# A change to a kernel

A Trainium2 kernel in raw Bass. Each change is traced through the code before it is run; then its result is given, and at the end why.

## The inputs

From the reference program:

~~~python
kernel_name = 'mk_flamingo_gated_d1_seqx_r8_1a69ce'
~~~

The reference program's inputs, by name, type and shape:

~~~text
x: float32 [128, 64, 128]
ctx_768: float32 [128, 64, 96]
g_xattn: float32 [1]
g_ffn: float32 [1]
L0_xattn_g_x: float32 [128]
L0_xattn_b_x: float32 [128]
L0_xattn_g_c: float32 [96]
L0_xattn_b_c: float32 [96]
L0_xattn_Wq: float32 [128, 1024]
L0_xattn_Wk: float32 [96, 1024]
L0_xattn_Wv: float32 [96, 1024]
L0_xattn_Wo: float32 [1024, 128]
L0_ffn_router_w: float32 [128, 14]
L0_ffn_w1: float32 [14, 128, 256]
L0_ffn_b1: float32 [14, 256]
L0_ffn_w2: float32 [14, 256, 128]
L0_ffn_b2: float32 [14, 128]
~~~

## The kernel

This version passes the check below. Parts that the changes do not touch are left out, as marked.

~~~python
from contextlib import ExitStack
import concourse.bass as bass
from concourse import mybir
F32 = mybir.dt.float32
F32R = mybir.dt.float32r
BF16 = mybir.dt.bfloat16
I32 = mybir.dt.int32
ALU = mybir.AluOpType
ACT = mybir.ActivationFunctionType
AX = mybir.AxisListType
P = 128
SEQ = 64
DH = 64
EPS = 1e-5
SCALE = float(DH) ** -0.5
RSQRT_SEED = float(0x5F3759DF)
NEWTON = 3
LOOP_FROM, LOOP_TO = 2, 14
RING = 8
def gated_block_kernel(nc, x, ctx768, g_xattn, g_ffn, g_x, b_x, g_c, b_c, Wq, Wk, Wv, Wo,
                       router_w, w1, b1, w2, b2, out):
    B, N, D = x.shape
    C = ctx768.shape[2]
    INNER = Wq.shape[1]
    H = INNER // DH
    M8 = INNER // P
    HG = H // 4
    E, _, F = w1.shape
    FK = F // P
    TOK = B * N
    GT = 2 * P
    GROUPS = TOK // GT
    PAIRS = TOK // P
    REGION = TOK + P
    ROW = D + D + 2
    TILES = -(-(TOK // P + E - 1) // RING) * RING
    assert N == SEQ and D == P and GROUPS == 2 * (LOOP_TO + 2)
    rows_dram = nc.dram_tensor("rows_by_expert", [E * REGION + P, ROW], F32, kind="Internal").ap()
# ... lines 39 to 41 left out
    with ExitStack() as stack:
        def sb(name, shape, dt=F32):
            return stack.enter_context(nc.sbuf_tensor(name, shape, dt))
        def psum(name, shape):
            return stack.enter_context(nc.psum_tensor(name, shape, F32))
        def sem(name):
            return stack.enter_context(nc.semaphore(name))
# ... lines 49 to 60 left out
        before = sb("before", [P, P], BF16)
# ... lines 62 to 74 left out
        QT, KT = sb("QT", [P, 2, M8, GT]), sb("KT", [P, 2, M8, GT])
        V = sb("V", [P, 2, 2, INNER])
# ... lines 77 to 107 left out
        HALF = M8 * GT
# ... lines 109 to 125 left out
        psM = psum("psM", [P, 512])
# ... lines 127 to 146 left out
        s_oproj, s_aT = sem("s_oproj"), sem("s_aT")
# ... lines 148 to 150 left out
        s_logit, s_lmax, s_dl, s_el = sem("s_logit"), sem("s_lmax"), sem("s_dl"), sem("s_el")
# ... lines 152 to 163 left out
        NEWT = 3 + 3 * NEWTON + 1
        N_SMALL = 10 * 16
        class Plan:
            def __init__(self, u, k, tail=False):
                self.k, self.j = k, k // 2
                self.odd = k % 2 == 1
                self.g = 2 * u + k // 2
                self.s = 4 * u + k
                self.u = u
                self.fixed = isinstance(u, int)
            def group(self, lag):
                g = self.g - lag
                if self.fixed and not 0 <= g < GROUPS:
                    return None
                return g
            def pair(self, lag):
                s = self.s - lag
                if self.fixed and not 0 <= s < PAIRS:
                    return None
                return s
            def par(self, lag=0):
                return (self.j - lag) % 2
            def uses(self, lag):
                return self.u + (self.j - lag - self.par(lag)) // 2 + 1
        STEPS_U = GROUPS // 2 + 2
        def run(eng, step):
            for u in range(LOOP_FROM):
                for k in range(4):
                    step(Plan(u, k))
            with eng.Fori(LOOP_FROM, LOOP_TO) as u:
                for k in range(4):
                    step(Plan(u, k))
            for u in range(LOOP_TO, STEPS_U):
                for k in range(4):
                    step(Plan(u, k))
        def ffn_run(eng, ffn):
            for t in range(RING):
                ffn(t, 0, t, [t - n >= 0 for n in range(4)])
            with eng.Fori(1, TILES // RING) as v:
                for i in range(RING):
                    ffn(v * RING + i, v, i, [True] * 4)
            for i in range(3):
                ffn(TILES + i, TILES // RING, i, [i - n < 0 for n in range(4)])
        block = stack.enter_context(nc.Block())
        @block.sync
        def _(sp):
            def load_in(g, par, used):
                sp.dma_start(x_in[:, par, :, :], x_t[g]).then_inc(s_in[par], 16)
                sp.dma_start(c_in[:, par, :, :], c_t[g]).then_inc(s_in[par], 16)
# ... lines 213 to 225 left out
            def step(p):
                if p.odd:
                    return
                ahead, now = p.group(-4), p.group(0)
                a = sp.snap(ahead) if ahead is not None and not p.fixed else ahead
                b = sp.snap(now) if now is not None and not p.fixed else now
                if ahead is not None:
                    sp.wait_ge(s_zm, 2 * (p.g + 3))
                    load_in(a, p.par(), 0)
                if now is not None:
                    if not (p.fixed and p.g < 2):
                        sp.wait_ge(s_x2, p.g - 1)
                    sp.dma_start(x_res[:, p.par(), :, :], x_t[b]).then_inc(s_res[p.par()], 16)
# ... lines 239 to 253 left out
            def load_rows(t, i, trips):
                r = sp.value_load(row_tab[0:1, bass.ds(t, 1)], min_val=0, max_val=E * REGION)
                if not (isinstance(t, int) and t < RING):
                    sp.wait_ge(f_scat[i], 16 * trips)
                sp.dma_start(tile_rows[i], rows_dram[bass.ds(r, P), :]).then_inc(f_load[i], 16)
# ... lines 259 to 264 left out
        def _(pool):
# ... lines 266 to 287 left out
            def norm_in(p):
                g = p.group(-2)
                if g is None:
                    return
# ... lines 292 to 304 left out
            def norm_x2(p):
                g = p.group(2)
                if g is None:
                    return
                par = p.par()
                n2 = rows[:, par, :, D:2 * D]
                pool.wait_ge(s_newton, NEWT * (p.g + 3))
                pool.tensor_tensor(n2, rows[:, par, :, 0:D], rstd[:, 4:6].unsqueeze(2).to_broadcast([P, 2, D]),
                                   ALU.mult).then_inc(s_n2m, 1)
                pool.wait_ge(s_n2m, p.g - 1)
                pool.tensor_tensor(n2, n2, shift[:, 4:6].unsqueeze(2).to_broadcast([P, 2, D]),
                                   ALU.add).then_inc(s_n2, 1)
            def split_in(p):
                g = p.group(-2)
                if g is None:
                    return
# ... lines 321 to 329 left out
            def send(p):
                g = p.group(3)
                if g is None:
                    return
# ... lines 334 to 345 left out
            def step(p):
                if p.odd:
                    split_in(p)
                    send(p)
                else:
                    norm_in(p)
                    norm_x2(p)
# ... lines 353 to 357 left out
            def send_out(t, i, trips):
                pool.wait_ge(f_out, t + 1)
                pool.sem_inc(f_send, 1)
                pool.indirect_dma_start(out_rows, bass.IndirectOffsetOnAxis(tile_rows[i][:, ROW - 1:ROW].bitcast(I32), 0),
                                        tile_out[i], None, bounds_check=TOK - 1, oob_is_err=False).then_inc(f_scat[i], 16)
            with pool.Fori(0, TILES // RING) as v:
                for i in range(RING):
                    send_out(v * RING + i, i, v)
            for i in range(RING):
                pool.wait_ge(f_scat[i], 16 * (TILES // RING))
        @block.scalar
        def _(act):
            small = ((gx_col[:, :], g_x.rearrange("(p a) -> p a", a=1)), (bx_col[:, :], b_x.rearrange("(p a) -> p a", a=1)),
                     (gc_col[:, :], g_c.rearrange("(p a) -> p a", a=1)), (bc_col[:, :], b_c.rearrange("(p a) -> p a", a=1)),
                     (gates[:, 0:1], g_xattn.rearrange("(p a) -> p a", a=1).to_broadcast([P, 1])),
                     (gates[:, 1:2], g_ffn.rearrange("(p a) -> p a", a=1).to_broadcast([P, 1])),
                     (rw_sb[:, :], router_w))
            for dst, src in small:
                act.dma_start(dst, src).then_inc(s_small, 16)
            act.wait_ge(s_small, 16 * len(small))
            act.activation(tanhs[:, :], gates[:, :], ACT.Tanh).then_inc(s_tanh, 1)
            def weight_high(i, dst, raw):
                act.activation(dst, raw, ACT.Copy).then_inc(s_wh, 1)
            def prep(p):
                if p.group(-2) is None:
                    return
                act.wait_ge(s_prep, p.g + 3)
                if not (p.fixed and p.g < -1):
                    act.wait_ge(s_lo, 2 * (p.g + 2))
                act.activation(xf[:, :], psM[:, 0:GT], ACT.Identity, bias=bx_col[:, :], scale=gx_col[:, :]).then_inc(s_xf, 1)
                act.activation(cf[:, :], psM[0:C, GT:2 * GT], ACT.Identity, bias=bc_col[:, :], scale=gc_col[:, :]).then_inc(s_xf, 1)
            def job(p, n):
                if p.group(-1) is None:
                    return
                par = p.par(-1)
                act.wait_ge(s_job, 12 * (p.g + 1) + n + 1)
                if n < 4:
                    dst = QT[:, par, 2 * n:2 * n + 2, :].rearrange("p m t -> p (m t)")
                elif n == 4 or 7 <= n <= 9:
                    m = 0 if n == 4 else n - 6
                    dst = KT[:, par, 2 * m:2 * m + 2, :].rearrange("p m t -> p (m t)")
                else:
                    pr, half = (0, n - 5) if n < 7 else (1, n - 10)
                    dst = V[:, par, pr, 512 * half:512 * half + 512]
                act.activation(dst, psJ[n % 2][:, :], ACT.Copy).then_inc(s_jobev, 1)
            def values_high(p):
                s = p.pair(2)
                if s is None:
                    return
                act.wait_ge(s_pv, p.s - 1)
                dst = OT_h[:, :, (p.k % 2) * P:(p.k % 2 + 1) * P].rearrange("p m (b q) -> p b m q", b=2)
                act.activation(dst, psO[:, :].rearrange("p (b m q) -> p b m q", b=2, m=M8), ACT.Copy).then_inc(s_oh, 1)
            def probs_out(p, half):
                if p.pair(1) is None:
                    return
                act.wait_ge(s_pt, 2 * (p.s - 1) + half + 1)
                act.activation(PTs[:, half, :], psT[:, :], ACT.Copy).then_inc(s_ptev, 1)
            def expo(p):
                if p.pair(0) is None:
                    return
                act.wait_ge(s_sub, p.s + 1)
                act.activation(probs[:, p.k % 2, :, :], probs[:, p.k % 2, :, :], ACT.Exp, scale=SCALE).then_inc(s_exp, 1)
            def attn_out(p):
                if p.group(1) is None:
                    return
                act.wait_ge(s_oproj, p.g)
                act.activation(aT[:, :], psM[:, 0:GT], ACT.Copy, scale=tanhs[:, 0:1]).then_inc(s_aT, 1)
            def norm_T(p):
                if p.group(2) is None:
                    return
                act.wait_ge(s_postb, p.g - 1)
                act.activation(n2T[:, :], psM[:, 0:GT], ACT.Copy).then_inc(s_n2T, 1)
            def route_exp(p):
                if p.group(3) is None:
                    return
                act.wait_ge(s_dl, p.g - 2)
                act.activation(el[:, :, :], dl[:, :, :], ACT.Exp).then_inc(s_el, 1)
            def step(p):
                if p.odd:
                    job(p, 7)
                    expo(p)
                    job(p, 8)
                    job(p, 9)
                    values_high(p)
                    job(p, 10)
                    prep(p)
                    probs_out(p, 0)
                    job(p, 11)
                    probs_out(p, 1)
                    norm_T(p)
                    attn_out(p)
                else:
                    job(p, 0)
                    job(p, 1)
                    expo(p)
                    job(p, 2)
                    values_high(p)
                    job(p, 3)
                    probs_out(p, 0)
                    job(p, 4)
                    job(p, 5)
                    probs_out(p, 1)
                    job(p, 6)
                    route_exp(p)
            for i, (dst, raw) in enumerate(((Wq_h[:, :], raw_q), (Wk_h[:, :], raw_k), (Wv_h[:, :], raw_v),
                                            (Wo_h[:, :, :].rearrange("p m d -> p (m d)"), raw_o))):
                if i == 0:
                    act.wait_ge(s_raw, 64)
                weight_high(i, dst, raw)
            for g in (-2, -1):
                prep(Plan(-1, 2 * (g + 2)))
            for n in range(12):
                job(Plan(-1, 2), n)
            run(act, step)
            def ffn(t, v, i, on):
                if on[0]:
                    act.wait_ge(f_t1, t + 1)
                    act.activation(n2_T[i % 2], psJ[i % 2][:, 0:P], ACT.Copy).then_inc(f_t1ev, 1)
                if on[1]:
                    act.wait_ge(f_pre, t)
                    act.activation(hid[(i - 1) % 2], pre[(i - 1) % 2], ACT.Gelu).then_inc(f_gelu, 1)
                if on[2]:
                    act.wait_ge(f_t2, t - 1)
                    act.activation(hid_T[i % 2], psS[:, 512 * (i % 2):512 * (i % 2) + F], ACT.Copy).then_inc(f_t2ev, 1)
            ffn_run(act, ffn)
        @block.tensor
        def _(pe):
            misc = [None]
            def misc_free():
                if misc[0] is not None:
                    pe.wait_ge(*misc[0])
            def split3(outs, w_h, w_l, r_h, r_l):
                return [lambda: pe.matmul(outs, w_h, r_h, start=True, stop=False),
                        lambda: pe.matmul(outs, w_h, r_l, start=False, stop=False),
                        lambda: pe.matmul(outs, w_l, r_h, start=False, stop=True)]
            def prep(p):
                if p.group(-2) is None:
                    return
                misc_free()
                pe.wait_ge(s_z, 2 * (p.g + 3))
                for t in range(2):
                    pe.transpose(psM[:, P * t:P * t + P], zx[:, t, :], ident[:, :])
                for t in range(2):
                    last = pe.transpose(psM[0:C, GT + P * t:GT + P * t + P], zc[:, t, :], ident[:, :])
                last.then_inc(s_prep, 1)
                misc[0] = (s_xf, 2 * (p.g + 3))
            def job(p, n, half=None, ahead=None):
                if p.group(-1) is None:
                    if ahead:
                        ahead()
                    return
                par = p.par(-1)
                bank = psJ[n % 2]
                if half != 1:
                    if n == 0:
                        pe.wait_ge(s_lo, 2 * (p.g + 2))
                    if not (p.fixed and 12 * (p.g + 1) + n < 2):
                        pe.wait_ge(s_jobev, 12 * (p.g + 1) + n - 1)
                if n < 5 or 7 <= n <= 9:
                    w_h, w_l, r_h, r_l = (Wq_h, Wq_l, XT_h, XT_l) if n < 4 else (Wk_h, Wk_l, CT_h, CT_l)
                    m0 = 2 * n if n < 4 else 0 if n == 4 else 2 * (n - 6)
                    products = []
                    for i in range(2):
                        cols = slice((m0 + i) * P, (m0 + i + 1) * P)
                        products += split3(bank[:, GT * i:GT * i + GT], w_h[:, cols], w_l[:, cols], r_h[:, par, :], r_l[:, par, :])
                    middle = 3
                else:
                    pr, h = (0, n - 5) if n < 7 else (1, n - 10)
                    tok, cols = slice(pr * P, pr * P + P), slice(512 * h, 512 * h + 512)
                    products = split3(bank[:, :], CT_h[:, par, tok], CT_l[:, par, tok], Wv_h[:, cols], Wv_l[:, cols])
                    middle = 2
                products = {None: products, 0: products[:middle], 1: products[middle:]}[half]
                for product in products[:-1]:
                    product()
                if ahead:
                    ahead()
                last = products[-1]()
                if half != 0:
                    last.then_inc(s_job, 1)
            def scores(p, part_of_4):
                if p.pair(0) is None:
                    return
                tok = (p.k % 2) * P
                for g in range(HG // 4 * part_of_4, HG // 4 * (part_of_4 + 1)):
                    for b in range(2):
                        for c in range(2):
                            for r in range(2):
                                part = slice(64 * r, 64 * r + 64)
                                m = 2 * g + c
                                col = 512 * r + (2 * g + b) * SEQ
                                cols = slice(tok + SEQ * b, tok + SEQ * b + SEQ)
                                last = pe.matmul(psS[64 * c:64 * c + 64, col:col + SEQ],
                                                 QT[part, p.par(), m, cols], KT[part, p.par(), m, cols],
                                                 start=True, stop=True)
                if part_of_4 == 3:
                    last.then_inc(s_qk, 1)
            def value_sums(p, part_of_4):
                if p.pair(2) is None:
                    return
                for m in range(M8 // 4 * part_of_4, M8 // 4 * (part_of_4 + 1)):
                    for h in range(2):
                        for b in range(2):
                            part = slice(64 * b, 64 * b + 64)
                            head = 2 * m + h
                            col = 512 * b + m * SEQ
                            last = pe.matmul(psO[64 * h:64 * h + 64, col:col + SEQ],
                                             V[part, p.par(1), p.k % 2, head * DH:head * DH + DH],
                                             PTs[part, h, m * SEQ:(m + 1) * SEQ],
                                             start=True, stop=True)
                if part_of_4 == 3:
                    last.then_inc(s_pv, 1)
            def scores_ready(p):
                s = p.s + 1
                if p.fixed and s >= PAIRS:
                    return
                if not (p.fixed and s < 1):
                    pe.wait_ge(s_sub, s)
                if p.odd:
                    pe.wait_ge(s_jobev, 12 * (p.g + 1) + 10)
            def sums_ready(p):
                if p.pair(2) is None:
                    return
                pe.wait_ge(s_ptev, 2 * (p.s - 1))
                if not (p.fixed and p.s < 3):
                    pe.wait_ge(s_ol, p.s - 2)
            def probs_T(p, half):
                if p.pair(1) is None:
                    return
                if half == 0:
                    pe.wait_ge(s_norm, p.s)
                if not (p.fixed and 2 * (p.s - 1) + half < 1):
                    pe.wait_ge(s_ptev, 2 * (p.s - 1) + half)
                for g in range(HG):
                    src = probs[:, (p.k - 1) % 2, 8 * half + 2 * g:8 * half + 2 * g + 2, :].rearrange("p b k -> p (b k)")
                    last = pe.transpose(psT[:, P * g:P * g + P], src, ident[:, :])
                last.then_inc(s_pt, 1)
            def out_proj(p, ahead):
                if p.group(1) is None:
                    ahead()
                    return
                misc_free()
                pe.wait_ge(s_oh, 2 * p.g)
                for m in range(M8):
                    pe.matmul(psM[:, 0:GT], Wo_h[:, m, :], OT_h[:, m, :], start=(m == 0), stop=False)
                    pe.matmul(psM[:, 0:GT], Wo_l[:, m, :], OT_h[:, m, :], start=False, stop=False)
                pe.wait_ge(s_ol, 2 * p.g)
                for m in range(M8):
                    if m == M8 - 1:
                        ahead()
                    last = pe.matmul(psM[:, 0:GT], Wo_h[:, m, :], OT_l[:, m, :], start=False, stop=(m == M8 - 1))
                last.then_inc(s_oproj, 1)
                misc[0] = (s_aT, p.g)
            def post_a(p):
                if p.group(2) is None:
                    return
                pe.wait_ge(s_aT, p.g - 1)
                for t in range(2):
                    last = pe.transpose(psM[:, P * t:P * t + P], aT[:, P * t:P * t + P], ident[:, :])
                last.then_inc(s_posta, 1)
                misc[0] = (s_x2, p.g - 1)
            def post_b(p):
                if p.group(2) is None:
                    return
                misc_free()
                pe.wait_ge(s_n2, p.g - 1)
                for t in range(2):
                    last = pe.transpose(psM[:, P * t:P * t + P], rows[:, p.par(), t, D:2 * D], ident[:, :])
                last.then_inc(s_postb, 1)
                misc[0] = (s_n2T, p.g - 1)
            def router(p):
                if p.group(3) is None:
                    return
                misc_free()
                pe.wait_ge(s_n2T, p.g - 2)
                for t in range(2):
                    last = pe.matmul(psM[:, E * t:E * t + E], n2T[:, P * t:P * t + P], rw_sb[:, :], start=True, stop=True)
                last.then_inc(s_logit, 1)
                misc[0] = (s_dl, p.g - 2)
            def rank(p):
                if p.group(3) is None:
                    return
                misc_free()
                pe.wait_ge(s_hot, p.g - 2)
                pe.matmul(psM[:, 0:E], before[:, :], onehot[:, 0, :], start=True, stop=True)
                pe.matmul(psM[:, E:2 * E], ones_b[:, :], onehot[:, 0, :], start=True, stop=False)
                pe.matmul(psM[:, E:2 * E], before[:, :], onehot[:, 1, :], start=False, stop=True)
                pe.matmul(psM[:, 2 * E:3 * E], ones_b[:, :], onehot[:, 0, :], start=True, stop=False)
                pe.matmul(psM[:, 2 * E:3 * E], ones_b[:, :], onehot[:, 1, :], start=False, stop=True).then_inc(s_rank, 1)
                misc[0] = (s_ranked, p.g - 2)
            def step(p):
                if p.k == 0:
                    misc[0] = (s_aT, p.g - 1) if p.group(2) is not None else misc[0]
                if p.odd:
                    scores(p, 0)
                    job(p, 7, 0)
                    scores(p, 1)
                    job(p, 7, 1)
                    scores(p, 2)
                    job(p, 8, 0)
                    scores(p, 3)
                    job(p, 8, 1, lambda: sums_ready(p))
                    value_sums(p, 0)
                    job(p, 9, 0)
                    value_sums(p, 1)
                    job(p, 9, 1)
                    value_sums(p, 2)
                    job(p, 10, 0)
                    value_sums(p, 3)
                    job(p, 10, 1)
                    prep(p)
                    probs_T(p, 0)
                    job(p, 11, 0)
                    rank(p)
                    job(p, 11, 1)
                    probs_T(p, 1)
                    post_b(p)
                    out_proj(p, lambda: scores_ready(p))
                else:
                    scores(p, 0)
                    job(p, 0, 0)
                    scores(p, 1)
                    job(p, 0, 1)
                    scores(p, 2)
                    job(p, 1, 0)
                    scores(p, 3)
                    job(p, 1, 1, lambda: sums_ready(p))
                    value_sums(p, 0)
                    job(p, 2, 0)
                    value_sums(p, 1)
                    job(p, 2, 1)
                    value_sums(p, 2)
                    job(p, 3, 0)
                    value_sums(p, 3)
                    job(p, 3, 1)
                    post_a(p)
                    probs_T(p, 0)
                    job(p, 4)
                    job(p, 5, 0)
                    router(p)
                    job(p, 5, 1)
                    probs_T(p, 1)
                    job(p, 6, ahead=lambda: scores_ready(p))
            pe.wait_ge(s_cc, 2)
            prep(Plan(-1, 0))
            prep(Plan(-1, 2))
            pe.wait_ge(s_wl, 4)
            for n in range(12):
                job(Plan(-1, 2), n)
            pe.wait_ge(s_jobev, 10)
            run(pe, step)
            def ffn(t, v, i, on):
                if on[0]:
                    if not (isinstance(t, int) and t < 2):
                        pe.wait_ge(f_t1ev, t - 1)
                    pe.wait_ge(f_load[i], 16 * (v + 1))
                    pe.transpose(psJ[i % 2][:, 0:P], tile_rows[i][:, D:2 * D], ident[:, :]).then_inc(f_t1, 1)
                if on[1]:
                    at = pe.value_load(f_tab[0:1, bass.ds(t - 1, 1)], min_val=0, max_val=(E - 1) * F)
                    bank = (psM, psT)[(i - 1) % 2]
                    pe.wait_ge(f_t1ev, t)
                    if not (isinstance(t, int) and t < 3):
                        pe.wait_ge(f_pre, t - 2)
                    pe.matmul(bank[:, 0:F], n2_T[(i - 1) % 2], w1_sb[:, bass.ds(at, F)], start=True, stop=True).then_inc(f_w1, 1)
                if on[2]:
                    pe.wait_ge(f_gelu, t - 1)
                    if not (isinstance(t, int) and t < 4):
                        pe.wait_ge(f_t2ev, t - 3)
                    for k in range(FK):
                        last = pe.transpose(psS[:, 512 * (i % 2) + P * k:512 * (i % 2) + P * k + P],
                                            hid[i % 2][:, P * k:P * k + P], ident[:, :])
                    last.then_inc(f_t2, 1)
                if on[3]:
                    at = pe.value_load(f_tab[0:1, bass.ds(t - 3, 1)], min_val=0, max_val=(E - 1) * F)
                    o = 512 * ((i - 3) % 2)
                    pe.wait_ge(f_t2ev, t - 2)
                    if not (isinstance(t, int) and t < 5):
                        pe.wait_ge(f_sum, t - 4)
                    for k in range(FK):
                        last = pe.matmul(psO[:, o:o + D], hid_T[(i - 1) % 2][:, P * k:P * k + P],
                                         w2_sb[:, bass.ds(at + k * D, D)], start=(k == 0), stop=(k == FK - 1))
                    last.then_inc(f_w2, 1)
            pe.wait_ge(s_ffn, 32)
            pe.wait_ge(s_tab, 13)
            ffn_run(pe, ffn)
        @block.vector
        def _(dve):
            def stats_in(p):
                if p.group(-2) is None:
                    return
                par = p.par()
                dve.wait_ge(s_in[par], 32 * p.uses(-2))
                if not (p.fixed and p.g < -1):
                    dve.wait_ge(s_agg, 4 * (p.g + 2))
                for t in range(2):
                    dve.bn_stats(bn6[:, t, :], x_in[:, par, t, :]).then_inc(s_stat, 1)
                for t in range(2):
                    dve.bn_stats(bn6[:, 2 + t, :], c_in[:, par, t, :]).then_inc(s_stat, 1)
            def stats_in_done(p):
                if p.group(-2) is not None:
                    dve.wait_ge(s_stat, 4 * (p.g + 3))
                    if not (p.fixed and p.g < -1):
                        dve.wait_ge(s_newton, NEWT * (p.g + 2))
            def means_in(p):
                if p.group(-2) is None:
                    return
                for t in range(4):
                    dve.bn_aggr(mv[:, t, :], bn6[:, t, :]).then_inc(s_agg, 1)
            def roots(p):
                if p.group(-2) is None and p.group(2) is None:
                    return
                n = NEWT * (p.g + 2)
                if p.group(-2) is not None:
                    dve.wait_ge(s_agg, 4 * (p.g + 3))
                if p.group(2) is not None:
                    dve.wait_ge(s_agg2, 2 * (p.g - 1))
                dve.tensor_tensor(nw[:, :], mv[:, :, 1], var_mul[:, :], ALU.mult).then_inc(s_newton, 1)
                dve.wait_ge(s_newton, n + 1)
                dve.tensor_tensor(nw[:, :], nw[:, :], var_add[:, :], ALU.add).then_inc(s_newton, 1)
                dve.wait_ge(s_newton, n + 2)
                if not (p.fixed and p.g < -1):
                    if not (p.fixed and p.g + 1 >= GROUPS):
                        dve.wait_ge(s_z, 2 * (p.g + 2))
                if not (p.fixed and not 0 <= p.g - 3 < GROUPS):
                    dve.wait_ge(s_n2, p.g - 2)
                dve.tensor_scalar(rstd[:, :].bitcast(I32), nw[:, :].bitcast(I32), -0.5, RSQRT_SEED,
                                  ALU.mult, ALU.add).then_inc(s_newton, 1)
                n += 3
                for _ in range(NEWTON):
                    dve.wait_ge(s_newton, n)
                    dve.tensor_tensor(nq[:, :], rstd[:, :], rstd[:, :], ALU.mult).then_inc(s_newton, 1)
                    dve.wait_ge(s_newton, n + 1)
                    dve.scalar_tensor_tensor(nq[:, :], nq[:, :], -0.5, nw[:, :], ALU.mult, ALU.mult).then_inc(s_newton, 1)
                    dve.wait_ge(s_newton, n + 2)
                    dve.scalar_tensor_tensor(rstd[:, :], nq[:, :], 1.5, rstd[:, :], ALU.add, ALU.mult).then_inc(s_newton, 1)
                    n += 3
                dve.wait_ge(s_newton, n)
                dve.scalar_tensor_tensor(shift[:, :], mv[:, :, 0], -1.0, rstd[:, :], ALU.mult, ALU.mult).then_inc(s_newton, 1)
            def scores_max(p):
                if p.pair(0) is None:
                    return
                dve.wait_ge(s_qk, p.s + 1)
                dve.tensor_reduce(row_max[:, :], psS[:, :].rearrange("p (n k) -> p n k", k=SEQ), AX.X,
                                  ALU.max).then_inc(s_max, 1)
            def scores_sub(p):
                if p.pair(0) is None:
                    return
                dve.wait_ge(s_max, p.s + 1)
                dve.tensor_tensor(probs[:, p.k % 2, :, :], psS[:, :].rearrange("p (n k) -> p n k", k=SEQ),
                                  row_max[:, :].unsqueeze(2).to_broadcast([P, 16, SEQ]), ALU.subtract).then_inc(s_sub, 1)
            def sums(p):
                if p.pair(0) is None:
                    return
                pr = probs[:, p.k % 2, :, :]
                dve.wait_ge(s_exp, p.s + 1)
                dve.tensor_reduce(row_sum[:, :], pr, AX.X, ALU.add).then_inc(s_sum, 1)
                dve.wait_ge(s_sum, p.s + 1)
                dve.reciprocal(row_inv[:, :], row_sum[:, :]).then_inc(s_inv, 1)
            def normalise(p):
                if p.pair(0) is None:
                    return
                pr = probs[:, p.k % 2, :, :]
                dve.wait_ge(s_inv, p.s + 1)
                dve.tensor_tensor(pr, pr, row_inv[:, :].unsqueeze(2).to_broadcast([P, 16, SEQ]), ALU.mult).then_inc(s_norm, 1)
            def values_low(p):
                if p.pair(2) is None:
                    return
                cols = slice((p.k % 2) * P, (p.k % 2 + 1) * P)
                hi = OT_h[:, :, cols].rearrange("p m (b q) -> p b m q", b=2)
                lo = OT_l[:, :, cols].rearrange("p m (b q) -> p b m q", b=2)
                dve.wait_ge(s_oh, p.s - 1)
                dve.tensor_tensor(lo, psO[:, :].rearrange("p (b m q) -> p b m q", b=2, m=M8), hi,
                                  ALU.subtract).then_inc(s_ol, 1)
            def residual(p):
                if p.group(2) is None:
                    return
                par = p.par()
                dve.wait_ge(s_res[par], 16 * p.uses(2))
                if not (p.fixed and p.g < 4):
                    dve.wait_ge(s_scat[par], 32 * p.uses(4))
                    dve.wait_ge(s_agg2, 2 * (p.g - 2))
                dve.wait_ge(s_posta, p.g - 1)
                dve.tensor_tensor(rows[:, par, :, 0:D], psM[:, 0:GT].rearrange("p (t d) -> p t d", t=2),
                                  x_res[:, par, :, :], ALU.add).then_inc(s_x2, 1)
                dve.wait_ge(s_x2, p.g - 1)
                for t in range(2):
                    dve.bn_stats(bn6[:, 4 + t, :], rows[:, par, t, 0:D]).then_inc(s_stat2, 1)
            def residual_done(p):
                if p.group(2) is not None:
                    dve.wait_ge(s_stat2, 2 * (p.g - 1))
            def means_x2(p):
                if p.group(2) is None:
                    return
                for t in range(2):
                    dve.bn_aggr(mv[:, 4 + t, :], bn6[:, 4 + t, :]).then_inc(s_agg2, 1)
            def route(p):
                if p.group(3) is None:
                    return
                n, par = 6 * (p.g - 3), p.par(3)
                logits = psM[:, 0:2 * E].rearrange("p (t e) -> p t e", t=2)
                dve.wait_ge(s_logit, p.g - 2)
                dve.tensor_reduce(lmax[:, :], logits, AX.X, ALU.max).then_inc(s_lmax, 1)
                dve.wait_ge(s_lmax, p.g - 2)
                dve.tensor_tensor(dl[:, :, :], logits, lmax[:, :].unsqueeze(2).to_broadcast([P, 2, E]),
                                  ALU.subtract).then_inc(s_dl, 1)
                dve.wait_ge(s_dl, p.g - 2)
                dve.tensor_scalar(cand[:, :, :], dl[:, :, :], 0.0, 2.0 * E, ALU.is_lt, ALU.mult).then_inc(s_route, 1)
                dve.wait_ge(s_route, n + 1)
                dve.tensor_tensor(cand[:, :, :], cand[:, :, :], e_iota[:, :, :], ALU.add).then_inc(s_route, 1)
                dve.wait_ge(s_route, n + 2)
                dve.tensor_reduce(first[:, :], cand[:, :, :], AX.X, ALU.min).then_inc(s_route, 1)
                dve.wait_ge(s_route, n + 3)
                dve.tensor_tensor(onehot[:, :, :], e_iota[:, :, :], first[:, :].unsqueeze(2).to_broadcast([P, 2, E]),
                                  ALU.is_equal).then_inc(s_hot, 1)
                dve.wait_ge(s_el, p.g - 2)
                dve.tensor_reduce(den[:, :], el[:, :, :], AX.X, ALU.add).then_inc(s_route, 1)
                dve.wait_ge(s_route, n + 4)
                dve.reciprocal(inv[:, :], den[:, :]).then_inc(s_route, 1)
                dve.wait_ge(s_route, n + 5)
                dve.tensor_scalar(rows[:, par, :, 2 * D], inv[:, :], tanhs[:, 1:2], None, ALU.mult).then_inc(s_route, 1)
            def places(p):
                if p.group(3) is None:
                    return
                n, par = 3 * (p.g - 3), p.par(3)
                dve.wait_ge(s_rank, p.g - 2)
                if not (p.fixed and p.g < 4):
                    dve.wait_ge(s_ranked, p.g - 3)
                dve.tensor_tensor(place[:, :, :], psM[:, 0:2 * E].rearrange("p (t e) -> p t e", t=2),
                                  next_row[:, :].unsqueeze(1).to_broadcast([P, 2, E]), ALU.add).then_inc(s_place, 1)
                dve.wait_ge(s_place, n + 1)
                dve.tensor_tensor(next_row[:, :], next_row[:, :], psM[:, 2 * E:3 * E], ALU.add).then_inc(s_ranked, 1)
                dve.tensor_tensor(place[:, :, :], place[:, :, :], onehot[:, :, :], ALU.mult).then_inc(s_place, 1)
                dve.wait_ge(s_place, n + 2)
                with nc.allow_low_precision(reason="whole numbers below 2**24"):
                    dve.tensor_reduce(place_i[:, par, :], place[:, :, :], AX.X, ALU.add).then_inc(s_place, 1)
            def step(p):
                if p.odd:
                    scores_max(p)
                    scores_sub(p)
                    sums(p)
                    values_low(p)
                    normalise(p)
                    places(p)
                else:
                    stats_in(p)
                    scores_max(p)
                    stats_in_done(p)
                    scores_sub(p)
                    means_in(p)
                    residual(p)
                    residual_done(p)
                    sums(p)
                    means_x2(p)
                    values_low(p)
                    normalise(p)
                    roots(p)
                    route(p)
            dve.wait_ge(s_const, 15)
            dve.tensor_copy(e_iota[:, :, :], e_int[:, :, :])
            dve.tensor_copy(next_row[:, :], r_int[:, :])
            dve.tensor_copy(t_f[:, :], t_int[:, :]).then_inc(s_tab, 1)
            for g in (-2, -1):
                q = Plan(-1, 2 * (g + 2))
                stats_in(q)
                stats_in_done(q)
                means_in(q)
                roots(q)
                if g == -2:
                    for i, (lo, hi, raw) in enumerate(((Wq_l[:, :], Wq_h[:, :], raw_q), (Wk_l[:, :], Wk_h[:, :], raw_k),
                                                       (Wv_l[:, :], Wv_h[:, :], raw_v),
                                                       (Wo_l[:, :, :].rearrange("p m d -> p (m d)"),
                                                        Wo_h[:, :, :].rearrange("p m d -> p (m d)"), raw_o))):
                        dve.wait_ge(s_wh, i + 1)
                        dve.tensor_tensor(lo, raw, hi, ALU.subtract).then_inc(s_wl, 1)
            dve.wait_ge(s_tanh, 1)
            dve.wait_ge(s_tab, 1)
            run(dve, step)
            def link(ins, n):
                ins.then_inc(s_tab, 1)
                dve.wait_ge(s_tab, n)
            dve.wait_ge(s_ranked, GROUPS)
            link(dve.tensor_copy(next_i[:, :], next_row[0:1, :]), 2)
            link(dve.tensor_tensor(n_tiles[:, :], next_row[0:1, :], r_int[0:1, :], ALU.subtract), 3)
            link(dve.tensor_scalar(ends_i[:, :], n_tiles[:, :], float(P - 1), None, ALU.add), 4)
            link(dve.tensor_scalar(ends_i[:, :], ends_i[:, :], 7, None, ALU.logical_shift_right), 5)
            link(dve.tensor_copy(n_tiles[:, :], ends_i[:, :]), 6)
            link(dve.tensor_tensor_scan(cum[:, :], one14[:, :], n_tiles[:, :], 0.0, ALU.mult, ALU.add), 7)
            link(dve.tensor_tensor(past[:, :, :], t_f[:, :].unsqueeze(2).to_broadcast([1, TILES, E]),
                                   cum[:, :].unsqueeze(1).to_broadcast([1, TILES, E]), ALU.is_ge), 8)
            link(dve.tensor_reduce(t_expert[:, :], past[:, :, :], AX.X, ALU.add), 9)
            link(dve.tensor_tensor(past[:, :, :], past[:, :, :], n_tiles[:, :].unsqueeze(1).to_broadcast([1, TILES, E]),
                                   ALU.mult), 10)
            link(dve.tensor_reduce(t_start[:, :], past[:, :, :], AX.X, ALU.add), 11)
            link(dve.tensor_tensor(t_row[:, :], t_f[:, :], t_start[:, :], ALU.subtract), 12)
            dve.tensor_scalar(f_tab[:, :], t_expert[:, :], float(E - 1), float(F), ALU.min, ALU.mult)
            dve.tensor_scalar(d_tab[:, :], t_expert[:, :], float(E - 1), float(D), ALU.min, ALU.mult)
            dve.tensor_scalar(t_start[:, :], t_expert[:, :], float(REGION), None, ALU.mult).then_inc(s_dummy, 1)
            dve.wait_ge(s_dummy, 1)
            dve.scalar_tensor_tensor(t_row[:, :], t_row[:, :], float(P), t_start[:, :], ALU.mult, ALU.add).then_inc(s_dummy, 1)
            dve.wait_ge(s_dummy, 2)
            dve.tensor_scalar(row_tab[:, :], t_row[:, :], float(E * REGION), None, ALU.min).then_inc(s_tab, 1)
            def ffn(t, v, i, on):
                if on[1]:
                    at = dve.value_load(f_tab[0:1, bass.ds(t - 1, 1)], min_val=0, max_val=(E - 1) * F)
                    if not (isinstance(t, int) and t < 3):
                        dve.wait_ge(f_gelu, t - 2)
                    dve.wait_ge(f_w1, t)
                    dve.tensor_tensor(pre[(i - 1) % 2], (psM, psT)[(i - 1) % 2][:, 0:F], b1_sb[:, bass.ds(at, F)],
                                      ALU.add).then_inc(f_pre, 1)
                if on[3]:
                    r = (i - 3) % RING
                    o = 512 * ((i - 3) % 2)
                    at = dve.value_load(d_tab[0:1, bass.ds(t - 3, 1)], min_val=0, max_val=(E - 1) * D)
                    if not (isinstance(t, int) and t < 4):
                        dve.wait_ge(f_out, t - 3)
                    dve.wait_ge(f_w2, t - 2)
                    dve.tensor_tensor(ysum[:, :], psO[:, o:o + D], b2_sb[:, bass.ds(at, D)], ALU.add).then_inc(f_sum, 1)
                    if not (isinstance(t, int) and t - 3 < RING):
                        dve.wait_ge(f_scat[r], 16 * (v + (i - 3) // RING))
                    dve.wait_ge(f_sum, t - 2)
                    dve.scalar_tensor_tensor(tile_out[r], ysum[:, :], tile_rows[r][:, 2 * D:2 * D + 1],
                                             tile_rows[r][:, 0:D], ALU.mult, ALU.add).then_inc(f_out, 1)
            dve.wait_ge(s_bias, 32)
            dve.wait_ge(s_tab, 13)
            ffn_run(dve, ffn)
_INS = ['x', 'ctx_768', 'g_xattn', 'g_ffn', 'L0_xattn_g_x', 'L0_xattn_b_x', 'L0_xattn_g_c', 'L0_xattn_b_c',
        'L0_xattn_Wq', 'L0_xattn_Wk', 'L0_xattn_Wv', 'L0_xattn_Wo', 'L0_ffn_router_w', 'L0_ffn_w1', 'L0_ffn_b1',
        'L0_ffn_w2', 'L0_ffn_b2']
def kernel(**inputs):
    import numpy as _np
    import concourse.bacc as _bacc
    from concourse import mybir as _mybir
    from concourse.bass_utils import run_bass_kernel_spmd as _run
    nc = _bacc.Bacc("TRN2", target_bir_lowering=False, num_devices=1)
    arrays, args = {}, []
    for name in _INS:
        a = _np.ascontiguousarray(inputs[name])
        arrays[f"in_{name}_dram"] = a
        args.append(nc.dram_tensor(f"in_{name}_dram", a.shape, _mybir.dt.from_np(a.dtype), kind="ExternalInput").ap())
    shape = tuple(inputs['x'].shape)
    args.append(nc.dram_tensor("out_dram", shape, _mybir.dt.from_np(_np.dtype('float32')), kind="ExternalOutput").ap())
# ... lines 998 to 1001 left out
~~~

## The check

Each version is built for the chip and then run in the instruction-level simulator with its race detector on. The run must end, and the outputs must be finite and agree with the reference within bounds. A version can fail by a data race, a semaphore race, a deadlock, NaN or inf, wrong values, a read of memory that it has not written, or a refusal by the build. The simulator fills memory that was never written with NaN and refuses most reads of bytes that still belong to an earlier tile.

## Change 1, to the kernel above

~~~diff
--- before.py
+++ after.py
@@ -435,22 +435,23 @@
             def step(p):
                 if p.odd:
                     job(p, 7)
-                    expo(p)
                     job(p, 8)
                     job(p, 9)
+                    expo(p)
+                    norm_T(p)
                     values_high(p)
                     job(p, 10)
+                    probs_out(p, 0)
                     prep(p)
-                    probs_out(p, 0)
                     job(p, 11)
                     probs_out(p, 1)
-                    norm_T(p)
                     attn_out(p)
                 else:
                     job(p, 0)
                     job(p, 1)
+                    route_exp(p)
+                    job(p, 2)
                     expo(p)
-                    job(p, 2)
                     values_high(p)
                     job(p, 3)
                     probs_out(p, 0)
@@ -458,7 +459,6 @@
                     job(p, 5)
                     probs_out(p, 1)
                     job(p, 6)
-                    route_exp(p)
             for i, (dst, raw) in enumerate(((Wq_h[:, :], raw_q), (Wk_h[:, :], raw_k), (Wv_h[:, :], raw_v),
                                             (Wo_h[:, :, :].rearrange("p m d -> p (m d)"), raw_o))):
                 if i == 0:
@@ -610,6 +610,7 @@
             def post_a(p):
                 if p.group(2) is None:
                     return
+                misc_free()
                 pe.wait_ge(s_aT, p.g - 1)
                 for t in range(2):
                     last = pe.transpose(psM[:, P * t:P * t + P], aT[:, P * t:P * t + P], ident[:, :])
@@ -662,38 +663,38 @@
                     job(p, 9, 1)
                     value_sums(p, 2)
                     job(p, 10, 0)
+                    post_b(p)
                     value_sums(p, 3)
                     job(p, 10, 1)
-                    prep(p)
                     probs_T(p, 0)
                     job(p, 11, 0)
-                    rank(p)
+                    prep(p)
                     job(p, 11, 1)
                     probs_T(p, 1)
-                    post_b(p)
                     out_proj(p, lambda: scores_ready(p))
                 else:
                     scores(p, 0)
                     job(p, 0, 0)
                     scores(p, 1)
                     job(p, 0, 1)
+                    router(p)
                     scores(p, 2)
                     job(p, 1, 0)
                     scores(p, 3)
                     job(p, 1, 1, lambda: sums_ready(p))
                     value_sums(p, 0)
                     job(p, 2, 0)
+                    post_a(p)
                     value_sums(p, 1)
                     job(p, 2, 1)
                     value_sums(p, 2)
                     job(p, 3, 0)
                     value_sums(p, 3)
                     job(p, 3, 1)
-                    post_a(p)
                     probs_T(p, 0)
                     job(p, 4)
                     job(p, 5, 0)
-                    router(p)
+                    rank(p)
                     job(p, 5, 1)
                     probs_T(p, 1)
                     job(p, 6, ahead=lambda: scores_ready(p))
@@ -868,6 +869,10 @@
                 dve.wait_ge(s_route, n + 3)
                 dve.tensor_tensor(onehot[:, :, :], e_iota[:, :, :], first[:, :].unsqueeze(2).to_broadcast([P, 2, E]),
                                   ALU.is_equal).then_inc(s_hot, 1)
+            def weight(p):
+                if p.group(3) is None:
+                    return
+                n, par = 6 * (p.g - 3), p.par(3)
                 dve.wait_ge(s_el, p.g - 2)
                 dve.tensor_reduce(den[:, :], el[:, :, :], AX.X, ALU.add).then_inc(s_route, 1)
                 dve.wait_ge(s_route, n + 4)
@@ -896,9 +901,9 @@
                     sums(p)
                     values_low(p)
                     normalise(p)
-                    places(p)
                 else:
                     stats_in(p)
+                    route(p)
                     scores_max(p)
                     stats_in_done(p)
                     scores_sub(p)
@@ -909,8 +914,9 @@
                     means_x2(p)
                     values_low(p)
                     normalise(p)
+                    places(p)
+                    weight(p)
                     roots(p)
-                    route(p)
             dve.wait_ge(s_const, 15)
             dve.tensor_copy(e_iota[:, :, :], e_int[:, :, :])
             dve.tensor_copy(next_row[:, :], r_int[:, :])
~~~

### Trace

1. The hunks, in order.
- ACT `step`: in the odd step `expo` goes after job 9, `norm_T` moves up to follow it, and `probs_out(p, 0)` goes ahead of `prep`. In the even step `route_exp` moves up after job 1 and `expo` after job 2. Touched, among others: psM, n2T, el, probs.
- PE `post_a` gains `misc_free()`.
- PE `step`: psM users become router, post_a, rank (even) and post_b, prep, out_proj (odd).
- DVE `route` is split; its tail becomes `weight` (el, den, inv, rows column 2D, s_route).
- DVE `step`: `route` follows `stats_in`; `places` and `weight` sit before `roots` in the even step.

2. Is every psM result evacuated before the next writer? At middle g=10, router's `misc_free` waits s_aT 9, set by `attn_out` of step 9. `post_a` now waits `(s_dl, p.g - 2)` = 8, after both DVE reads of the logits. Rank waits s_x2 9, the residual's read. post_b waits s_ranked 8; the `next_row` add that raises it follows a wait on the `place` add, so both reads are covered. prep waits s_n2T 9, and out_proj waits s_xf 26. Each handover closes in this bank.

3. Does `misc` hold at the edges? At g=0 and 1 only prep and out_proj run, with s_xf targets. At g=2 there is no router, so post_a waits s_aT 1 and post_b waits s_x2 1. In the loop, k=0 resets it to `(s_aT, p.g - 1)`, and k=2 inherits `(s_aT, p.g)` from k=1, the same number. GROUPS = 32, so g=34 (u=17, k=0) has group(2) None: misc stays `(s_n2T, 32)` from post_b at g=33, where prep and out_proj are absent. Router at 34 waits s_n2T 32, and rank waits s_dl 32. Nothing stale is left.

4. Can the even step deadlock? DVE now waits s_logit before `scores_max`. PE reaches router after scores 0, 1 and job 0, needing s_lo, s_jobev, s_aT and s_n2T from the preceding odd step. ACT's `route_exp` waits s_dl, which DVE gives right after. PE job 4 needs ACT job 2, behind `route_exp` only. post_a needs s_dl; residual needs s_posta; rank needs s_x2 and s_hot, both raised earlier on DVE. `places` needs s_rank: PE gets there through probs_T(0), whose s_norm is the previous pair, and job 5, which needs ACT job 3, behind `values_high`, behind value_sums. No edge points forward.

5. Can the odd step deadlock? post_b needs s_n2, from the Pool after `roots` of the even step, which follows `places` and `weight`; none needs the odd PE stream. ACT's `norm_T` stands behind job 9 and `expo`; `expo` needs s_qk, issued before. job(11,0) needs s_jobev through job 9, ahead of `norm_T`. probs_T(1) needs `probs_out(p, 0)`, which now precedes ACT `prep`. out_proj needs s_xf, s_oh 2g and s_ol 2g, all reachable.

6. Do the split counts agree? `route` makes s_route n+1 to n+3, `weight` n+4 to n+6, with n = 6(g-3) in both. All come from DVE in the old sequence, so each wait has one meaning. `weight` defines n and par itself; el is guarded by s_el.

7. Reused scratch: does the next `route` overwrite dl while ACT reads it? `weight` waited s_el in the previous step. el is rewritten only after the next s_dl, behind the wait on n+4. onehot is rewritten after the wait `s_place, n + 2` (DVE reader), and PE's reads finished by s_rank. n2T is rewritten after s_postb, which follows router in PE order; the Trainium skill's TensorE page says matmuls complete in program order. aT is rewritten after s_oproj, later than post_a.

8. rows column 2D and place_i at step g belong to group g-3. The earlier same-parity user g-5 was waited out by `residual` at step g-1 through s_scat. Does `send` wait for `weight`, now later than `places`? Its lines are left out. The last `weight` instruction still raises s_route to 6(g-2), a usable target; the printed lines show no fault.

9. No operand, dtype or buffer is new; open sums in psJ lie in other banks than psM, so the inserted starts clear nothing of theirs.

10. Nothing printed fails. The riskiest access is post_a writing psM over the logits, closed by its new `misc_free()`; the unseen wait in `send` is the remaining doubt. The forecast is a pass.

Verdict before the run: it passes the check (chance of passing: 82 in 100).

### Result

The version passed the check.

## Why change 1 passed

A near version failed with a data race:

~~~text
PsumBankConflict: PSUM bank conflict (core 0): PE WRITE(psM) and the earlier DVE READ(psM) both use PSUM bank 2, partitions 0-31, and nothing orders them: the earlier instruction is DVE instruction #157 and engine PE is only synchronized with DVE instructions through #150.
Prior Instruction I-5850 : DVE TensorTensor wait:S[s_lmax]>=1 out=[dt.float32@dl_set:[[28, 128], [1, 28]]] in=[dt.float32@psM_set:[[512, 128], [1, 28]], dt.float32@lmax_set:[[2, 128], [1, 2], [0, 14]]] op=AluOpType.subtract  update:S[s_dl]++1
[cut]
~~~

From that version to this one:

~~~diff
--- before.py
+++ after.py
@@ -611,4 +611,5 @@
                 if p.group(2) is None:
                     return
+                misc_free()
                 pe.wait_ge(s_aT, p.g - 1)
                 for t in range(2):
~~~

The riskiest place is `post_a`. The change moves `router` ahead of it in the even step, so the logits sit in `psM[:, E * t:E * t + E]` when the transposes write `psM[:, P * t:P * t + P]`, overlapping columns of one bank.

The transposes' own wait, `pe.wait_ge(s_aT, p.g - 1)`, concerns ACT's copy of the projection and says nothing of DVE's logits reads. In the passing kernel `post_a` came before `router`, straight after `out_proj`, so that wait was enough; the next psM user after `router` was `prep`, or `rank` in the last steps without a `prep`, and its `misc_free()` waited on s_dl.

The added `misc_free()` makes `post_a` wait `(s_dl, p.g - 2)`, set by `router`. DVE raises s_dl on the subtract, which itself follows a wait on s_lmax, so both reads of the logits are done.

The near version differs only by that line. Its message names the missing order: a PE WRITE of psM against the DVE TensorTensor subtract that waits `S[s_lmax]>=1` and updates s_dl, instruction #157, while PE is synchronized with DVE only through #150. The writing instruction is not named; `post_a` at p.g = 3, the first routed group, is likely. The message gives the rule: an access to a bank and quadrant (here bank 2, partitions 0-31) must be ordered after an earlier one to the same bank and quadrant by another engine. The Trainium skill's PSUM page likewise asks for guarding by bank and quadrant.

The trace in hindsight. The forecast was right. Steps 2 and 10 decided it: at g=10 `post_a` waits s_dl 8, which is p.g - 2, after both reads, and step 10 names the same access and the same closing line. Recounted: rank waits s_x2 9, post_b s_ranked 8, prep s_n2T 9, out_proj s_xf 26; at g=34 router waits s_n2T 32 and rank s_dl 32. Step 8 rested on the left-out lines of `send`; the passing run shows no fault there in the simulator, and settles nothing about the chip. Step 5 took `roots` to Pool's s_n2 through the printed `norm_x2`, while `norm_in`, ahead of it on the Pool queue, is partly left out; the run ended, so no hang arose there.

To carry over. When the users of one shared PSUM bank are reordered on TensorE, check for each user that it waits for the reader of its new predecessor's result; a wait on its own operand, as here on s_aT, may not cover that reader.
